# A change to a kernel

A Trainium2 kernel in raw Bass. Each change is traced through the code before it is run; then its result is given, and at the end why.

## The inputs

From the reference program:

~~~python
kernel_name = 'mk_early_fusion_d1_tok_img1024_r4_9833e4'
~~~

The reference program's inputs, by name, type and shape:

~~~text
x: float32 [32, 3, 96, 96]
txt: float32 [32, 32, 256]
L0_tok_W: float32 [768, 256]
L0_tok_b: float32 [256]
L0_tok_cls_token: float32 [1, 1, 256]
L0_tok_pos_embedding: float32 [1, 37, 256]
L0_tok_gamma: float32 [256]
L0_tok_beta: float32 [256]
L0_attn_Wq: float32 [256, 1024]
L0_attn_Wk: float32 [256, 1024]
L0_attn_Wv: float32 [256, 1024]
L0_attn_Wo: float32 [1024, 256]
L0_attn_rel_bias_table: float32 [32, 16]
L0_ffn_gate_w: float32 [256, 8]
L0_ffn_Wu: float32 [8, 256, 64]
L0_ffn_Wv: float32 [8, 256, 64]
L0_ffn_Wo: float32 [8, 64, 256]
~~~

## The kernel

This version passes the check below. Parts that the changes do not touch are left out, as marked.

~~~python
from contextlib import ExitStack
import numpy as np
import concourse.bass as bass
from concourse import mybir
F32 = mybir.dt.float32
F32R = mybir.dt.float32r
ALU = mybir.AluOpType
ACT = mybir.ActivationFunctionType
AX = mybir.AxisListType
P = 128
BATCH, CHAN, IMG, PATCH = 32, 3, 96, 16
SIDE = IMG // PATCH
NPATCH = SIDE * SIDE
NTOK = NPATCH + 1
NTXT = 32
S = NTOK + NTXT
SP = S + 1
D = 256
KD = D // P
PDIM = CHAN * PATCH * PATCH
KT = PDIM // P
HEADS, DH = 16, 64
PAIRS = HEADS // 2
HALF = PAIRS // 2
GB = 4
GROUPS = BATCH // GB
COLS = GB * SP
PCOLS = GB * NPATCH
E, R = 8, 64
FT = E * R // P
SLOTS = 2 * PAIRS
NREL = 2 * S - 1
BUCKETS = 32
EPS = 1e-5
SCALE = DH ** -0.5
PIECE = 768
TOP2_STEPS = 11
def fillers(n):
    return {
# ... lines 40 to 42 left out
        3: [("F", "tok", 0), ("B", "aback", 0)],
        4: [("F", "tok", 1), ("B", "aback", 1)],
        5: [("F", "tback", 0), ("F", "tback", 1)],
        6: [("B", "xb", 0), ("B", "xb", 1)],
        7: [("B", "logit", 0), ("B", "u", 0), ("B", "v", 0)],
        8: [("B", "u", 1), ("B", "v", 1)],
        9: [("B", "u", 2), ("B", "v", 2)],
        10: [("B", "u", 3), ("B", "v", 3), ("B", "wT", 0)],
        11: [("B", "mix", 0), ("B", "mix", 1), ("B", "mix", 2), ("B", "mix", 3)],
        12: [("F", "xf", 0), ("F", "xf", 1), ("B", "down", 0)],
        13: [("B", "down", 1)],
        14: [("B", "yback", 0), ("B", "yback", 1)],
        15: [("A", "woa", 0)],
    }.get(n, [])
def projections(n):
    if n % 2 == 0:
        return [("q", n // 2 + 2), ("k", n // 2 + 2)]
    return [("vback", (n + 1) // 2), ("vT", (n + 3) // 2)]
def exists(g, off):
    return not isinstance(g, int) or 0 <= g + off < GROUPS
def slot_jobs(g, n):
    off = {"F": 1, "A": 0, "B": -1}
    fill = [(k, i) for side, k, i in fillers(n) if exists(g, off[side])]
    proj = [(k, p) for k, p in projections(n) if exists(g, p // PAIRS)]
    return fill, proj
def body_jobs(g):
    return [j for n in range(SLOTS) for part in slot_jobs(g, n) for j in part]
SIDED = ("tok", "xf", "xb", "q", "k", "vback", "logit", "wT")
LOOP_FROM, LOOP_TO = 1, GROUPS - 1
BODY_LIST = {g: body_jobs(g) for g in range(-1, GROUPS + 1)}
BODY_BASE = {g: sum(len(BODY_LIST[b]) for b in range(-1, g)) for g in range(-1, GROUPS + 1)}
PER_BODY = len(BODY_LIST[LOOP_FROM])
SIDED_BASE = {g: sum(k in SIDED for b in range(-1, g) for k, _ in BODY_LIST[b]) for g in range(-1, GROUPS + 1)}
SIDED_PER_BODY = sum(k in SIDED for k, _ in BODY_LIST[LOOP_FROM])
assert PER_BODY % 2 == 0
class Job:
    def __init__(self, g, kind, i, off=0):
# ... lines 80 to 90 left out
        self.before = g * (PER_BODY // 2) + number // 2
        self.sided = g * SIDED_PER_BODY + sided
def projected(g, kind, p):
    early = p < (1 if kind == "vback" else 2)
    return Job(g, kind, p + PAIRS, -1) if early else Job(g, kind, p)
def alive(g, m):
    return not isinstance(g, int) or 0 <= SLOTS * g + m < SLOTS * GROUPS
def at_least(eng, semaphore, value):
    if not isinstance(value, int) or value > 0:
        eng.wait_ge(semaphore, value)
def build(nc, xp, txt, wtok, btok, cls, pos, gamma, beta, wqkv, wo, table, gatew, wup, wdown, onehot, out):
    with ExitStack() as ctx:
        def sb(name, shape, dt=F32):
            return ctx.enter_context(nc.sbuf_tensor(name, shape, dt))
        def pb(name):
            return ctx.enter_context(nc.psum_tensor(name, [P, 2, 512], F32))
        def sem(name):
            return ctx.enter_context(nc.semaphore(name))
        def pair_of(name, shape):
            return [sb(f"{name}_hi", shape, F32R), sb(f"{name}_lo", shape, F32R)]
# ... lines 111 to 122 left out
        gammab = sb("gammab", [NTOK, D])
        betab = sb("betab", [NTOK, D])
        gate_f = sb("gate_f", [P, KD, E])
        bias = sb("bias", [S, HEADS, S])
        x_raw = sb("x_raw", [P, KT, PCOLS])
        x_pix = sb("x_pix", [P, KT, 2, PCOLS], F32R)
        tok_a = sb("tok_a", [P, PCOLS])
        tokT = sb("tokT", [P, KD, GB * NTOK + NTXT])
        h_new = sb("h_new", [S, GB, D])
        h_mid = sb("h_mid", [S, GB, D])
        h_res = sb("h_res", [S, GB, D])
        xn = sb("xn", [S, GB, D])
        XT = pair_of("XT", [P, KD, GB, SP])
        XB = pair_of("XB", [P, KD, GB, SP])
        ln = {k: dict(st=sb(f"st_{k}", [S, GB, 6]), mv=sb(f"mv_{k}", [S, GB, 2]), ve=sb(f"ve_{k}", [S, GB]),
                      rs=sb(f"rs_{k}", [S, GB]), nm=sb(f"nm_{k}", [S, GB])) for k in ("tok", "front", "back")}
        Q = [pair_of(f"Q{i}", [P, GB, SP]) for i in range(2)]
        K = [sb(f"K{i}", [P, GB, 2, SP], F32R) for i in range(2)]
        vT = sb("vT", [P, GB, SP])
        V = [pair_of(f"V{i}", [S, GB, P]) for i in range(2)]
        prob = sb("prob", [S, 4, 4, S])
        mx = sb("mx", [S, 2, 4])
        sm = sb("sm", [S, 2, 4])
        rc = sb("rc", [S, 2, 4])
        PT = [sb(f"PT{i}", [S, 2, 2, 2, SP], F32R) for i in range(2)]
        ctx_a = sb("ctx_a", [P, 2, 2 * SP])
        ctx_f = sb("ctx_f", [P, 2, GB, SP])
# ... lines 150 to 152 left out
        logit = sb("logit", [S, GB, E])
# ... lines 154 to 161 left out
        wT = pair_of("wT", [E, GB, SP])
# ... lines 163 to 177 left out
        piece_split = sem("piece_split")
# ... lines 179 to 189 left out
        max_ready, shifted, exp_done, sum_ready, recip_ready, probs_ready = map(
            sem, ("max_ready", "shifted", "exp_done", "sum_ready", "recip_ready", "probs_ready"))
        probsT_done, probsT_hi, probsT_lo = map(sem, ("probsT_done", "probsT_hi", "probsT_lo"))
        ctx_done, ctx_a_ready, ctx_summed, ctx_hi, ctx_lo = map(sem, ("ctx_done", "ctx_a_ready", "ctx_summed", "ctx_hi", "ctx_lo"))
        x_loaded, x_hi, x_split, txt_loaded, mid_loaded, res_loaded, stored = map(
            sem, ("x_loaded", "x_hi", "x_split", "txt_loaded", "mid_loaded", "res_loaded", "stored"))
        tok_scaled, tok_gamma, tok_final = map(sem, ("tok_scaled", "tok_gamma", "tok_final"))
        ln_aggr, ln_var, ln_rstd, ln_shift, ln_out = ({k: sem(f"{nm}_{k}") for k in ln} for nm in (
            "ln_aggr", "ln_var", "ln_rstd", "ln_shift", "ln_out"))
        top2_step, logit_exp, gate_ready = map(sem, ("top2_step", "logit_exp", "gate_ready"))
        tanh_ready, s_hi, s_lo = map(sem, ("tanh_ready", "s_hi", "s_lo"))
        def part(w, *index):
            return [t[(slice(None), *index)] for t in w]
# ... lines 203 to 207 left out
        pieces = tok_pieces + qkv_pieces[:4]
        for a, b in zip(wo_pieces, qkv_pieces[4:7]):
            pieces += [a, b]
        pieces += qkv_pieces[7:] + up_pieces + down_pieces
        qkv_index = [2, 3, 4, 5, 7, 9, 11, 12]
        FIRST = 3
        split_slot = {(-1, 2): 3, (-1, 6): 4, (-1, 9): 5, (-1, 11): 6}
        split_slot.update({(0, n): 7 + n for n in range(len(pieces) - 7)})
        def staged(i):
            shape = pieces[i][1].shape
            v = stage[:, i % 2, 0:int(np.prod(shape[1:]))]
            if len(shape) == 3:
                return v.rearrange("p (a b) -> p a b", a=shape[1])
            return v.rearrange("p (a b c) -> p a b c", a=shape[1], b=shape[2])
        def images(ap):
            return ap.rearrange("p (b s) -> p b s", b=GB)
        def rows(ap):
            return ap.rearrange("p (b e) -> p b e", b=2)
        block = ctx.enter_context(nc.Block())
        @block.sync
        def _(sp):
            def load_piece(i):
                if i >= 2:
                    sp.wait_ge(piece_split, i - 1)
                sp.dma_start(staged(i), pieces[i][0]).then_inc(piece_loaded[i % 2], 16)
            def group_of(t, first, count):
                return t[first:first + count] if isinstance(first, int) else t[bass.ds(first, count)]
            def body(g):
                y_jobs = [Job(g, "yback", h) if exists(g, -1) else None for h in range(2)]
                value = {name: v if isinstance(v, int) else sp.snap(v) for name, v in (
                    ("x", g + 1), ("txt", g * GB + GB), ("out0", g * GB - GB), ("out1", g * GB + (2 - GB)),
                    ("split", g + 1), ("moved", g * 16 + 16), ("group", g + 2), ("stored", g * 32),
                    *((f"y{h}", job.before + 1) for h, job in enumerate(y_jobs) if job))}
                if exists(g, 1) and not (isinstance(g, int) and g < 0):
                    sp.wait_ge(x_split, value["split"])
                    sp.dma_start(x_raw[:], group_of(xp, value["x"], 1).rearrange("o p k n -> p (o k) n")).then_inc(x_loaded, 16)
                if exists(g, 1):
                    at_least(sp, mid_loaded, value["moved"])
                    sp.dma_start(h_new[NTOK:S, :, :],
                                 group_of(txt, value["txt"], GB).rearrange("b t e -> t b e")).then_inc(txt_loaded, 16)
                for i in {-1: range(3, 6), 0: range(7, len(pieces))}.get(g, []) if isinstance(g, int) else []:
                    load_piece(i)
                for h, job in enumerate(y_jobs):
                    if job:
                        sp.wait_ge(taken[job.bank], value[f"y{h}"])
                        sp.dma_start(group_of(out, value[f"out{h}"], 2).rearrange("b s e -> s b e"),
                                     y[:, 2 * h:2 * h + 2, :]).then_inc(stored, 16)
                if exists(g, 0):
                    at_least(sp, stored, value["stored"])
                    sp.wait_ge(mid_loaded, value["moved"])
                    sp.dma_start(h_res[:], h_mid[:]).then_inc(res_loaded, 16)
                if exists(g, 1):
                    sp.wait_ge(ln_out["front"], value["group"])
                    at_least(sp, res_loaded, value["moved"])
                    sp.dma_start(h_mid[:], h_new[:]).then_inc(mid_loaded, 16)
                if isinstance(g, int) and g == -1:
                    load_piece(6)
            sp.dma_start(x_raw[:], xp[0:1].rearrange("o p k n -> p (o k) n")).then_inc(x_loaded, 16)
            load_piece(0)
            load_piece(1)
            for dst, src in ((onehot_sb, onehot), (table_sb, table), (posb[:], pos), (h_res[0:1, 0, :], cls),
                             (h_res[1:NTOK, 0, :], btok.partition_broadcast(NPATCH)),
                             (gammab[:], gamma.partition_broadcast(NTOK)),
                             (betab[:], beta.partition_broadcast(NTOK)), (gate_f[:], gatew)):
                sp.dma_start(dst, src).then_inc(consts_loaded, 16)
            load_piece(2)
            body(-1)
            body(0)
            with sp.Fori(LOOP_FROM, LOOP_TO) as g:
                body(g)
            body(GROUPS - 1)
            body(GROUPS)
            sp.wait_ge(stored, 16 * 2 * GROUPS)
        @block.tensor
        def _(pe):
# ... lines 283 to 286 left out
            def wait_taken(*jobs, before=None):
                for job in {job.bank: job for job in jobs if not before or job.bank != before.bank}.values():
                    pe.wait_ge(taken[job.bank], job.before + 1)
# ... lines 290 to 362 left out
            def scores(g, m):
                p = m // 2
                if m % 2 == 0:
                    wait_taken(projected(g, "q", p), projected(g, "k", p))
                at_least(pe, scores_summed, g * SLOTS + m)
                for b in range(2):
                    img, at = 2 * (m % 2) + b, 256 * b
                    for h in range(2):
                        r = slice(DH * h, DH * h + DH)
                        pe.matmul(psS[0:S, h, at:at + 2 * SP], Q[p % 2][0][r, img, 0:S], K[p % 2][r, img, :, :],
                                  start=True, stop=False)
                        mm = pe.matmul(psS[0:S, h, at + SP:at + 2 * SP], Q[p % 2][1][r, img, 0:S],
                                       K[p % 2][r, img, 0, :], start=False, stop=True)
                mm.then_inc(scores_done, 1)
            def probs_transposed(g, m):
                pe.wait_ge(probs_ready, g * SLOTS + (m + 1))
                at_least(pe, probsT_lo, g * SLOTS + (m - 1))
                for b in range(2):
                    for h in range(2):
                        at = SP * (2 * b + h)
                        mm = pe.transpose(psT[0:S, m % 2, at:at + S], prob[:, m % 4, 2 * h + b, :], ident[0:S, 0:S])
                mm.then_inc(probsT_done, 1)
# ... lines 385 to 397 left out
            def body(g):
                static = isinstance(g, int)
                for n in range(SLOTS):
                    fill, proj = slot_jobs(g, n)
                    if alive(g, n + 2):
                        scores(g, n + 2)
                    for kind, i in fill[:1]:
                        dense(g, kind, i)
                    if alive(g, n):
                        probs_transposed(g, n)
                    for kind, i in fill[1:]:
                        dense(g, kind, i)
                    if alive(g, n - 1):
                        context(g, n - 1)
                    for kind, i in proj:
                        if static and g < 1 and kind == "q" and PAIRS * g + i < PAIRS:
                            pe.wait_ge(piece_split, qkv_index[i % PAIRS] + 1)
                        dense(g, kind, i)
# ... lines 416 to 435 left out
        def _(act):
            def piece(i):
                act.wait_ge(piece_loaded[i % 2], 16 * (i // 2 + 1))
                act.copy(pieces[i][1], staged(i)).then_inc(piece_hi, 1)
            def dense(g, kind, i):
                if kind in ("tback", "wob", "aback", "yback", "v", "mix"):
                    return
                job = Job(g, kind, i)
                ps = psD[:, job.bank, :]
                act.wait_ge(dense_done, job.number + 1)
                if kind == "tok":
                    if i == 1:
                        last = Job(g, "tok", 0)
                        act.wait_ge(taken[last.bank], last.before + 1)
                    act.copy(tok_a[:], ps[:, 0:PCOLS]).then_inc(side_a, 1)
                elif kind in ("xf", "xb"):
                    act.copy((XT if kind == "xf" else XB)[0][:, i, :, 0:S],
                             images(ps[:, 0:COLS])[:, :, 0:S]).then_inc(side_a, 1)
                elif kind == "q":
                    at_least(act, scores_done, g * SLOTS + (2 * i - 2))
                    act.copy(Q[i % 2][0][:, :, :], images(ps[:, 0:COLS])).then_inc(side_a, 1)
                elif kind == "k":
                    act.copy(K[i % 2][:, :, 0, :], images(ps[:, 0:COLS])).then_inc(side_a, 1)
                elif kind == "vT":
                    act.copy(vT[:, :, :], images(ps[:, 0:COLS])).then_inc(taken[job.bank], 1)
                elif kind == "vback":
                    at_least(act, ctx_done, g * SLOTS + (2 * i - 2))
                    act.copy(V[i % 2][0][:, :, :], images(ps[0:S, :])).then_inc(side_a, 1)
                elif kind == "woa":
                    act.copy(wo_part[:, i, :], ps[:, 0:COLS]).then_inc(taken[job.bank], 1)
                elif kind == "down":
                    act.copy(aT[:, i, :, :], images(ps[:, 0:COLS])).then_inc(taken[job.bank], 1)
                elif kind == "logit":
                    act.copy(logit_a[:], images(ps[0:S, 0:2 * E * GB])[:, :, 0:E]).then_inc(side_a, 1)
                elif kind == "u":
                    if i > 0:
                        last = Job(g, "u", i - 1)
                        act.wait_ge(taken[last.bank], last.before + 1)
                    act.activation(th[:], ps[:, 0:COLS], ACT.Tanh, scale=0.5).then_inc(tanh_ready, 1)
                elif kind == "wT":
                    act.copy(wT[0][:, :, 0:S], images(ps[0:E, 0:COLS])[:, :, 0:S]).then_inc(side_a, 1)
            def normalise(g, kind, off, src):
                act.wait_ge(ln_shift[kind], g + (off + 1))
                for b in range(GB):
                    last = act.activation(xn[:, b, :], src[:, b, :], ACT.Identity,
                                          bias=ln[kind]["nm"][:, b:b + 1], scale=ln[kind]["rs"][:, b:b + 1])
                last.then_inc(ln_out[kind], 1)
            def body(g):
                static = isinstance(g, int)
                for n in range(SLOTS):
                    fill, proj = slot_jobs(g, n)
                    if alive(g, n + 2):
                        m = n + 2
                        act.wait_ge(scores_done, g * SLOTS + (m + 1))
                        act.activation(prob[:, m % 4, :, :],
                                       psS[0:S, :, :].rearrange("p h (b c) -> p (h b) c", b=2)[:, :, 0:S],
                                       ACT.Copy, scale=SCALE).then_inc(scores_a, 1)
                    if alive(g, n + 1):
                        m = n + 1
                        act.wait_ge(shifted, g * SLOTS + (m + 1))
                        act.activation(prob[:, m % 4, :, :], prob[:, m % 4, :, :], ACT.Exp).then_inc(exp_done, 1)
                    for kind, i in fill[:1]:
                        dense(g, kind, i)
                    if alive(g, n):
                        m = n
                        act.wait_ge(probsT_done, g * SLOTS + (m + 1))
                        at_least(act, ctx_done, g * SLOTS + (m - 1))
                        act.copy(PT[m % 2][:, :, 0, :, 0:S],
                                 psT[0:S, m % 2, 0:4 * SP].rearrange("p (b h c) -> p b h c", b=2, h=2)[:, :, :, 0:S])\
                           .then_inc(probsT_hi, 1)
                    for kind, i in fill[1:]:
                        dense(g, kind, i)
                    if n == 9 and exists(g, -1):
                        act.wait_ge(top2_step, g * TOP2_STEPS + (5 - TOP2_STEPS))
                        act.activation(gate[:], gate[:], ACT.Exp).then_inc(logit_exp, 1)
                    if alive(g, n - 1):
                        m = n - 1
                        act.wait_ge(ctx_done, g * SLOTS + (m + 1))
                        at_least(act, ctx_summed, g * SLOTS + m)
                        act.copy(ctx_a[:, :, :], psC[:, :, 0:2 * SP]).then_inc(ctx_a_ready, 1)
                    for kind, i in proj:
                        dense(g, kind, i)
                    if n == 2 and exists(g, 1):
                        act.wait_ge(x_loaded, g * 16 + 32)
                        act.copy(x_pix[:, :, 0, :], x_raw[:, :, :]).then_inc(x_hi, 1)
                    if n == 5 and exists(g, -1):
                        normalise(g, "back", -1, h_res)
                    if n == 11 and exists(g, 1):
                        normalise(g, "front", 1, h_new)
                    if n == 11 and exists(g, -1):
                        for t in range(FT):
                            job = Job(g, "mix", t)
                            act.wait_ge(taken[job.bank], job.before + 1)
                            act.copy(sT[0][:, t, :], act_f[:, t, :]).then_inc(s_hi, 1)
                    if n % 2 == 0 and alive(g, n - 1):
                        m = n - 1
                        p = (m // 2) % PAIRS
                        act.wait_ge(ctx_summed, g * SLOTS + (m + 1))
                        act.copy(ctxT[0][:, p, :], ctx_f[:, p % 2, :, :].rearrange("p b s -> p (b s)")).then_inc(ctx_hi, 1)
                    if static and (g, n) in split_slot:
                        piece(split_slot[g, n])
# ... lines 537 to 551 left out
        def _(dve):
            def lo_part(lo, full, hi):
                return dve.tensor_tensor(lo, full, hi.bitcast(F32), ALU.subtract)
            def piece(i):
                dve.wait_ge(piece_hi, i + 1)
                lo_part(pieces[i][2], staged(i), pieces[i][1]).then_inc(piece_split, 1)
            def dense(g, kind, i):
# ... lines 559 to 574 left out
                elif kind in ("xf", "xb"):
                    X = XT if kind == "xf" else XB
# ... lines 577 to 609 left out
            def statistics(g, kind, off, src, n_rows):
                t = ln[kind]
                for b in range(GB):
                    dve.bn_stats(t["st"][0:n_rows, b, :], src[0:n_rows, b, :])
                dve.drain()
                for b in range(GB):
                    last = dve.bn_aggr(t["mv"][0:n_rows, b, :], t["st"][0:n_rows, b, :])
                last.then_inc(ln_aggr[kind], 1)
                dve.wait_ge(ln_aggr[kind], g + (off + 1))
                dve.tensor_scalar(t["ve"][0:n_rows, :], t["mv"][0:n_rows, :, 1], EPS, None, ALU.add).then_inc(ln_var[kind], 1)
            def shift_of(g, kind, off):
                t = ln[kind]
                dve.wait_ge(ln_rstd[kind], g + (off + 1))
                dve.scalar_tensor_tensor(t["nm"][:, :], t["mv"][:, :, 0], -1.0, t["rs"][:, :],
                                         ALU.mult, ALU.mult).then_inc(ln_shift[kind], 1)
            def top2(g, part_no):
                def step(k):
                    dve.wait_ge(top2_step, g * TOP2_STEPS + (k - TOP2_STEPS))
                four = (S, GB, E, E)
                if part_no == 0:
                    job = Job(g, "logit", 0)
                    dve.wait_ge(taken[job.bank], job.before + 1)
                    of_e = logit[:].unsqueeze(3).to_broadcast(four)
                    of_other = logit[:].unsqueeze(2).to_broadcast(four)
                    dve.tensor_tensor(above[:], of_other, of_e, ALU.is_gt).then_inc(top2_step, 1)
                    dve.tensor_tensor(same[:], of_other, of_e, ALU.is_equal).then_inc(top2_step, 1)
                    dve.tensor_reduce(top[:], logit[:], AX.X, ALU.max).then_inc(top2_step, 1)
                    step(2)
                    dve.tensor_tensor(same[:].rearrange("p b e f -> p b (e f)"), same[:].rearrange("p b e f -> p b (e f)"),
                                      earlier[0:S].rearrange("p e f -> p (e f)").unsqueeze(1).to_broadcast((S, GB, E * E)),
                                      ALU.mult).then_inc(top2_step, 1)
                    step(3)
                    dve.tensor_tensor(gate[:], logit[:], top[:].unsqueeze(2).to_broadcast((S, GB, E)),
                                      ALU.subtract).then_inc(top2_step, 1)
                    step(4)
                    dve.tensor_tensor(above[:], above[:], same[:], ALU.add).then_inc(top2_step, 1)
                    step(6)
                    dve.tensor_reduce(rank[:], above[:], AX.X, ALU.add).then_inc(top2_step, 1)
                    step(7)
                    dve.tensor_scalar(keep[:], rank[:], 1.5, None, ALU.is_lt).then_inc(top2_step, 1)
                else:
                    step(8)
                    dve.wait_ge(logit_exp, g + 0)
                    dve.tensor_tensor(gate[:], gate[:], keep[:], ALU.mult).then_inc(top2_step, 1)
                    step(9)
                    dve.tensor_reduce(wsum[:], gate[:], AX.X, ALU.add).then_inc(top2_step, 1)
                    step(10)
                    dve.reciprocal(wrec[:], wsum[:]).then_inc(top2_step, 1)
                    step(11)
                    dve.scalar_tensor_tensor(gate[:], gate[:], 0.5, wrec[:].unsqueeze(2).to_broadcast((S, GB, E)),
                                             ALU.mult, ALU.mult).then_inc(gate_ready, 1)
            def body(g):
                static = isinstance(g, int)
                for n in range(SLOTS):
                    fill, proj = slot_jobs(g, n)
                    for kind, i in fill[:1]:
                        dense(g, kind, i)
                    if alive(g, n + 1):
                        m = n + 1
                        dve.wait_ge(exp_done, g * SLOTS + (m + 1))
                        dve.tensor_reduce(sm[:, m % 2, :], prob[:, m % 4, :, :], AX.X, ALU.add).then_inc(sum_ready, 1)
                        dve.wait_ge(sum_ready, g * SLOTS + (m + 1))
                        dve.reciprocal(rc[:, m % 2, :], sm[:, m % 2, :]).then_inc(recip_ready, 1)
                    if alive(g, n + 2):
                        m = n + 2
                        dve.wait_ge(bias_added, g * SLOTS + (m + 1))
                        dve.scalar_tensor_tensor(
                            prob[:, m % 4, :, :],
                            psS[0:S, :, :].rearrange("p h (b c) -> p (h b) c", b=2)[:, :, SP:SP + S],
# ... lines 679 to 682 left out
                        lo_part(PT[m % 2][:, :, 1, :, 0:S],
                                psT[0:S, m % 2, 0:4 * SP].rearrange("p (b h c) -> p b h c", b=2, h=2)[:, :, :, 0:S],
                                PT[m % 2][:, :, 0, :, 0:S]).then_inc(probsT_lo, 1)
                    if alive(g, n + 2):
                        m = n + 2
                        dve.wait_ge(scores_summed, g * SLOTS + (m + 1))
                        dve.tensor_reduce(mx[:, m % 2, :], prob[:, m % 4, :, :], AX.X, ALU.max).then_inc(max_ready, 1)
                    for kind, i in fill[1:]:
                        dense(g, kind, i)
                    if n == 5 and exists(g, -1):
                        shift_of(g, "back", -1)
                    if n == 11 and exists(g, 1):
                        shift_of(g, "front", 1)
                    if alive(g, n - 1):
                        m = n - 1
                        p, img = (m // 2) % PAIRS, 2 * (m % 2)
# ... lines 699 to 708 left out
                    if exists(g, -1):
                        if n == 4:
                            last = Job(g, "aback", 1)
                            dve.wait_ge(taken[last.bank], last.before + 1)
                            statistics(g, "back", -1, h_res, S)
                        if n == 8:
                            top2(g, 0)
                        if n == 9:
                            top2(g, 1)
                    if exists(g, 1):
                        if n == 2:
                            dve.wait_ge(x_hi, g + 2)
                            lo_part(x_pix[:, :, 1, :], x_raw[:, :, :], x_pix[:, :, 0, :]).then_inc(x_split, 1)
                        if n == 6:
                            last = Job(g, "tback", 1)
                            dve.wait_ge(taken[last.bank], last.before + 1)
                            statistics(g, "tok", 1, h_new, NTOK)
                        if n == 7:
                            t = ln["tok"]
                            dve.wait_ge(ln_rstd["tok"], g + 2)
                            for b in range(GB):
                                last = dve.tensor_scalar(h_new[0:NTOK, b, :], h_new[0:NTOK, b, :], t["mv"][0:NTOK, b, 0:1],
                                                         t["rs"][0:NTOK, b:b + 1], ALU.subtract, ALU.mult)
                            last.then_inc(tok_scaled, 1)
                        if n == 10:
                            dve.wait_ge(tok_final, g * 2 + 4)
                            dve.wait_ge(txt_loaded, g * 16 + 32)
                            statistics(g, "front", 1, h_new, S)
                    if static and (g, n) in split_slot:
# ... lines 738 to 761 left out
        def _(pool):
            def power(g, kind, off, n_rows):
                t = ln[kind]
                pool.wait_ge(ln_var[kind], g + (off + 1))
                pool.tensor_tensor(t["rs"][0:n_rows, :], t["ve"][0:n_rows, :], minus_half[0:n_rows, :],
                                   ALU.pow).then_inc(ln_rstd[kind], 1)
            def affine(g, i):
                half = h_new[0:NTOK, 2 * i:2 * i + 2, :]
                pool.tensor_tensor(half, half, gammab[:].unsqueeze(1).to_broadcast((NTOK, 2, D)), ALU.mult)\
                    .then_inc(tok_gamma, 1)
                pool.wait_ge(tok_gamma, g * 2 + (3 + i))
                pool.tensor_tensor(half, half, betab[:].unsqueeze(1).to_broadcast((NTOK, 2, D)), ALU.add)\
                    .then_inc(tok_final, 1)
            def body(g):
                for n in range(SLOTS):
                    if alive(g, n + 1):
                        m = n + 1
                        pool.wait_ge(max_ready, g * SLOTS + (m + 1))
                        pr = prob[:, m % 4, :, :]
                        pool.tensor_tensor(pr, pr, mx[:, m % 2, :].unsqueeze(2).to_broadcast((S, 4, S)),
                                           ALU.subtract).then_inc(shifted, 1)
                    if alive(g, n + 2):
                        m = n + 2
                        p = (m // 2) % PAIRS
                        pool.wait_ge(scores_a, g * SLOTS + (m + 1))
                        pr = prob[:, m % 4, :, :].rearrange("p (h b) k -> p h b k", h=2)
                        pool.tensor_tensor(pr, pr, bias[:, 2 * p:2 * p + 2, :].unsqueeze(2).to_broadcast((S, 2, 2, S)),
                                           ALU.add).then_inc(bias_added, 1)
                    if alive(g, n + 1):
                        m = n + 1
                        pool.wait_ge(recip_ready, g * SLOTS + (m + 1))
                        pr = prob[:, m % 4, :, :]
                        pool.tensor_tensor(pr, pr, rc[:, m % 2, :].unsqueeze(2).to_broadcast((S, 4, S)),
                                           ALU.mult).then_inc(probs_ready, 1)
                    if n % 2 == 0 and alive(g, n - 1):
                        m = n - 1
                        p = (m // 2) % PAIRS
                        pool.wait_ge(ctx_hi, g * PAIRS + (m // 2 + 1))
                        pool.tensor_tensor(ctxT[1][:, p, :], ctx_f[:, p % 2, :, :].rearrange("p b s -> p (b s)"),
                                           ctxT[0][:, p, :].bitcast(F32), ALU.subtract).then_inc(ctx_lo, 1)
                    if n == 4 and exists(g, -1):
                        power(g, "back", -1, S)
                    if n == 6 and exists(g, 1):
                        power(g, "tok", 1, NTOK)
                    if n in (8, 9) and exists(g, 1):
                        pool.wait_ge(tok_scaled, g + 2)
                        affine(g, n - 8)
                    if n == 10 and exists(g, 1):
                        power(g, "front", 1, S)
                    if n == 11 and exists(g, -1):
                        for t in range(FT):
                            pool.wait_ge(s_hi, g * FT + (t + 1 - FT))
                            pool.tensor_tensor(sT[1][:, t, :], act_f[:, t, :], sT[0][:, t, :].bitcast(F32),
                                               ALU.subtract).then_inc(s_lo, 1)
# ... lines 816 to 846 left out
def kernel(**inputs):
# ... lines 848 to 873 left out
    args = [nc.dram_tensor(k, v.shape, F32, kind="ExternalInput").ap() for k, v in arrays.items()]
    out = nc.dram_tensor("out", (BATCH, S, D), F32, kind="ExternalOutput").ap()
# ... lines 876 to 879 left out
~~~

## The check

Each version is built for the chip and then run in the instruction-level simulator with its race detector on. The run must end, and the outputs must be finite and agree with the reference within bounds. A version can fail by a data race, a semaphore race, a deadlock, NaN or inf, wrong values, a read of memory that it has not written, or a refusal by the build. The simulator fills memory that was never written with NaN and refuses most reads of bytes that still belong to an earlier tile.

## Change 1, to the kernel above

~~~diff
--- before.py
+++ after.py
@@ -43,21 +43,20 @@
         3: [("F", "tok", 0), ("B", "aback", 0)],
         4: [("F", "tok", 1), ("B", "aback", 1)],
         5: [("F", "tback", 0), ("F", "tback", 1)],
-        6: [("B", "xb", 0), ("B", "xb", 1)],
-        7: [("B", "logit", 0), ("B", "u", 0), ("B", "v", 0)],
-        8: [("B", "u", 1), ("B", "v", 1)],
-        9: [("B", "u", 2), ("B", "v", 2)],
-        10: [("B", "u", 3), ("B", "v", 3), ("B", "wT", 0)],
-        11: [("B", "mix", 0), ("B", "mix", 1), ("B", "mix", 2), ("B", "mix", 3)],
-        12: [("F", "xf", 0), ("F", "xf", 1), ("B", "down", 0)],
-        13: [("B", "down", 1)],
-        14: [("B", "yback", 0), ("B", "yback", 1)],
-        15: [("A", "woa", 0)],
+        7: [("B", "xb", 0), ("B", "xb", 1)],
+        8: [("B", "logit", 0), ("B", "u", 0), ("B", "v", 0)],
+        9: [("B", "u", 1), ("B", "v", 1)],
+        10: [("B", "u", 2), ("B", "v", 2)],
+        11: [("B", "u", 3), ("B", "v", 3), ("B", "wT", 0), ("F", "xf", 0), ("F", "xf", 1)],
+        12: [("A", "woa", 0), ("B", "mix", 0), ("B", "mix", 1), ("B", "mix", 2), ("B", "mix", 3)],
+        13: [("B", "down", 0)],
+        14: [("B", "down", 1)],
+        15: [("B", "yback", 0), ("B", "yback", 1)],
     }.get(n, [])
 def projections(n):
-    if n % 2 == 0:
-        return [("q", n // 2 + 2), ("k", n // 2 + 2)]
-    return [("vback", (n + 1) // 2), ("vT", (n + 3) // 2)]
+    if n % 2 == 1:
+        return [("q", (n + 5) // 2), ("k", (n + 5) // 2)]
+    return [("vback", (n + 2) // 2), ("vT", (n + 4) // 2)]
 def exists(g, off):
     return not isinstance(g, int) or 0 <= g + off < GROUPS
 def slot_jobs(g, n):
@@ -91,7 +90,7 @@
         self.before = g * (PER_BODY // 2) + number // 2
         self.sided = g * SIDED_PER_BODY + sided
 def projected(g, kind, p):
-    early = p < (1 if kind == "vback" else 2)
+    early = p < {"q": 3, "k": 3, "vT": 2, "vback": 1}[kind]
     return Job(g, kind, p + PAIRS, -1) if early else Job(g, kind, p)
 def alive(g, m):
     return not isinstance(g, int) or 0 <= SLOTS * g + m < SLOTS * GROUPS
@@ -141,9 +140,9 @@
         vT = sb("vT", [P, GB, SP])
         V = [pair_of(f"V{i}", [S, GB, P]) for i in range(2)]
         prob = sb("prob", [S, 4, 4, S])
-        mx = sb("mx", [S, 2, 4])
-        sm = sb("sm", [S, 2, 4])
-        rc = sb("rc", [S, 2, 4])
+        mx = sb("mx", [S, 4, 4])
+        sm = sb("sm", [S, 4, 4])
+        rc = sb("rc", [S, 4, 4])
         PT = [sb(f"PT{i}", [S, 2, 2, 2, SP], F32R) for i in range(2)]
         ctx_a = sb("ctx_a", [P, 2, 2 * SP])
         ctx_f = sb("ctx_f", [P, 2, GB, SP])
@@ -193,7 +192,7 @@
         ctx_done, ctx_a_ready, ctx_summed, ctx_hi, ctx_lo = map(sem, ("ctx_done", "ctx_a_ready", "ctx_summed", "ctx_hi", "ctx_lo"))
         x_loaded, x_hi, x_split, txt_loaded, mid_loaded, res_loaded, stored = map(
             sem, ("x_loaded", "x_hi", "x_split", "txt_loaded", "mid_loaded", "res_loaded", "stored"))
-        tok_scaled, tok_gamma, tok_final = map(sem, ("tok_scaled", "tok_gamma", "tok_final"))
+        tok_gamma, tok_final = map(sem, ("tok_gamma", "tok_final"))
         ln_aggr, ln_var, ln_rstd, ln_shift, ln_out = ({k: sem(f"{nm}_{k}") for k in ln} for nm in (
             "ln_aggr", "ln_var", "ln_rstd", "ln_shift", "ln_out"))
         top2_step, logit_exp, gate_ready = map(sem, ("top2_step", "logit_exp", "gate_ready"))
@@ -210,6 +209,7 @@
             pieces += [a, b]
         pieces += qkv_pieces[7:] + up_pieces + down_pieces
         qkv_index = [2, 3, 4, 5, 7, 9, 11, 12]
+        wo_index = 8
         FIRST = 3
         split_slot = {(-1, 2): 3, (-1, 6): 4, (-1, 9): 5, (-1, 11): 6}
         split_slot.update({(0, n): 7 + n for n in range(len(pieces) - 7)})
@@ -232,36 +232,37 @@
                 sp.dma_start(staged(i), pieces[i][0]).then_inc(piece_loaded[i % 2], 16)
             def group_of(t, first, count):
                 return t[first:first + count] if isinstance(first, int) else t[bass.ds(first, count)]
-            def body(g):
-                y_jobs = [Job(g, "yback", h) if exists(g, -1) else None for h in range(2)]
+            def moves(g):
+                y_jobs = [Job(g, "yback", h, -1) if exists(g, -2) else None for h in range(2)]
                 value = {name: v if isinstance(v, int) else sp.snap(v) for name, v in (
-                    ("x", g + 1), ("txt", g * GB + GB), ("out0", g * GB - GB), ("out1", g * GB + (2 - GB)),
-                    ("split", g + 1), ("moved", g * 16 + 16), ("group", g + 2), ("stored", g * 32),
+                    ("x", g + 1), ("txt", g * GB + GB), ("out0", g * GB - 2 * GB), ("out1", g * GB + (2 - 2 * GB)),
+                    ("group", g + 1), ("loaded", g * 16), ("moved", g * 16 + 16), ("stored", g * 32 - 32),
                     *((f"y{h}", job.before + 1) for h, job in enumerate(y_jobs) if job))}
+                early, late = {-1: (range(0), range(3, 7)), 0: (range(7, 9), range(9, len(pieces)))}.get(
+                    g if isinstance(g, int) else None, (range(0), range(0)))
                 if exists(g, 1) and not (isinstance(g, int) and g < 0):
-                    sp.wait_ge(x_split, value["split"])
+                    sp.wait_ge(x_split, value["group"])
                     sp.dma_start(x_raw[:], group_of(xp, value["x"], 1).rearrange("o p k n -> p (o k) n")).then_inc(x_loaded, 16)
-                if exists(g, 1):
-                    at_least(sp, mid_loaded, value["moved"])
-                    sp.dma_start(h_new[NTOK:S, :, :],
-                                 group_of(txt, value["txt"], GB).rearrange("b t e -> t b e")).then_inc(txt_loaded, 16)
-                for i in {-1: range(3, 6), 0: range(7, len(pieces))}.get(g, []) if isinstance(g, int) else []:
+                for i in early:
                     load_piece(i)
                 for h, job in enumerate(y_jobs):
                     if job:
                         sp.wait_ge(taken[job.bank], value[f"y{h}"])
                         sp.dma_start(group_of(out, value[f"out{h}"], 2).rearrange("b s e -> s b e"),
                                      y[:, 2 * h:2 * h + 2, :]).then_inc(stored, 16)
+                if exists(g, -1):
+                    at_least(sp, stored, value["stored"])
+                    sp.dma_start(h_res[:], h_mid[:]).then_inc(res_loaded, 16)
                 if exists(g, 0):
-                    at_least(sp, stored, value["stored"])
-                    sp.wait_ge(mid_loaded, value["moved"])
-                    sp.dma_start(h_res[:], h_mid[:]).then_inc(res_loaded, 16)
+                    at_least(sp, res_loaded, value["loaded"])
+                    sp.wait_ge(ln_out["front"], value["group"])
+                    sp.dma_start(h_mid[:], h_new[:]).then_inc(mid_loaded, 16)
                 if exists(g, 1):
-                    sp.wait_ge(ln_out["front"], value["group"])
-                    at_least(sp, res_loaded, value["moved"])
-                    sp.dma_start(h_mid[:], h_new[:]).then_inc(mid_loaded, 16)
-                if isinstance(g, int) and g == -1:
-                    load_piece(6)
+                    at_least(sp, mid_loaded, value["moved"])
+                    sp.dma_start(h_new[NTOK:S, :, :],
+                                 group_of(txt, value["txt"], GB).rearrange("b t e -> t b e")).then_inc(txt_loaded, 16)
+                for i in late:
+                    load_piece(i)
             sp.dma_start(x_raw[:], xp[0:1].rearrange("o p k n -> p (o k) n")).then_inc(x_loaded, 16)
             load_piece(0)
             load_piece(1)
@@ -271,12 +272,12 @@
                              (betab[:], beta.partition_broadcast(NTOK)), (gate_f[:], gatew)):
                 sp.dma_start(dst, src).then_inc(consts_loaded, 16)
             load_piece(2)
-            body(-1)
-            body(0)
-            with sp.Fori(LOOP_FROM, LOOP_TO) as g:
-                body(g)
-            body(GROUPS - 1)
-            body(GROUPS)
+            for g in range(-1, LOOP_FROM + 1):
+                moves(g)
+            with sp.Fori(LOOP_FROM + 1, LOOP_TO) as g:
+                moves(g)
+            for g in range(LOOP_TO, GROUPS + 2):
+                moves(g)
             sp.wait_ge(stored, 16 * 2 * GROUPS)
         @block.tensor
         def _(pe):
@@ -399,9 +400,11 @@
                 static = isinstance(g, int)
                 for n in range(SLOTS):
                     fill, proj = slot_jobs(g, n)
-                    if alive(g, n + 2):
-                        scores(g, n + 2)
+                    if alive(g, n + 3):
+                        scores(g, n + 3)
                     for kind, i in fill[:1]:
+                        if static and (g, kind) == (0, "woa"):
+                            pe.wait_ge(piece_split, wo_index + 1)
                         dense(g, kind, i)
                     if alive(g, n):
                         probs_transposed(g, n)
@@ -462,6 +465,8 @@
                     at_least(act, ctx_done, g * SLOTS + (2 * i - 2))
                     act.copy(V[i % 2][0][:, :, :], images(ps[0:S, :])).then_inc(side_a, 1)
                 elif kind == "woa":
+                    if isinstance(g, int) and g == 0 and i == 0:
+                        act.wait_ge(piece_split, len(pieces))
                     act.copy(wo_part[:, i, :], ps[:, 0:COLS]).then_inc(taken[job.bank], 1)
                 elif kind == "down":
                     act.copy(aT[:, i, :, :], images(ps[:, 0:COLS])).then_inc(taken[job.bank], 1)
@@ -484,14 +489,14 @@
                 static = isinstance(g, int)
                 for n in range(SLOTS):
                     fill, proj = slot_jobs(g, n)
-                    if alive(g, n + 2):
-                        m = n + 2
+                    if alive(g, n + 3):
+                        m = n + 3
                         act.wait_ge(scores_done, g * SLOTS + (m + 1))
                         act.activation(prob[:, m % 4, :, :],
                                        psS[0:S, :, :].rearrange("p h (b c) -> p (h b) c", b=2)[:, :, 0:S],
                                        ACT.Copy, scale=SCALE).then_inc(scores_a, 1)
-                    if alive(g, n + 1):
-                        m = n + 1
+                    if alive(g, n + 2):
+                        m = n + 2
                         act.wait_ge(shifted, g * SLOTS + (m + 1))
                         act.activation(prob[:, m % 4, :, :], prob[:, m % 4, :, :], ACT.Exp).then_inc(exp_done, 1)
                     for kind, i in fill[:1]:
@@ -505,7 +510,7 @@
                            .then_inc(probsT_hi, 1)
                     for kind, i in fill[1:]:
                         dense(g, kind, i)
-                    if n == 9 and exists(g, -1):
+                    if n == 10 and exists(g, -1):
                         act.wait_ge(top2_step, g * TOP2_STEPS + (5 - TOP2_STEPS))
                         act.activation(gate[:], gate[:], ACT.Exp).then_inc(logit_exp, 1)
                     if alive(g, n - 1):
@@ -515,14 +520,14 @@
                         act.copy(ctx_a[:, :, :], psC[:, :, 0:2 * SP]).then_inc(ctx_a_ready, 1)
                     for kind, i in proj:
                         dense(g, kind, i)
-                    if n == 2 and exists(g, 1):
+                    if n == 0 and exists(g, 1):
                         act.wait_ge(x_loaded, g * 16 + 32)
                         act.copy(x_pix[:, :, 0, :], x_raw[:, :, :]).then_inc(x_hi, 1)
-                    if n == 5 and exists(g, -1):
+                    if n == 6 and exists(g, -1):
                         normalise(g, "back", -1, h_res)
-                    if n == 11 and exists(g, 1):
+                    if n == 10 and exists(g, 1):
                         normalise(g, "front", 1, h_new)
-                    if n == 11 and exists(g, -1):
+                    if n == 12 and exists(g, -1):
                         for t in range(FT):
                             job = Job(g, "mix", t)
                             act.wait_ge(taken[job.bank], job.before + 1)
@@ -662,16 +667,22 @@
                 static = isinstance(g, int)
                 for n in range(SLOTS):
                     fill, proj = slot_jobs(g, n)
+                    if n == 6 and exists(g, -1):
+                        shift_of(g, "back", -1)
+                    if n == 10 and exists(g, 1):
+                        shift_of(g, "front", 1)
+                    if alive(g, n + 2):
+                        m = n + 2
+                        dve.wait_ge(exp_done, g * SLOTS + (m + 1))
+                        dve.tensor_reduce(sm[:, m % 4, :], prob[:, m % 4, :, :], AX.X, ALU.add).then_inc(sum_ready, 1)
                     for kind, i in fill[:1]:
                         dense(g, kind, i)
-                    if alive(g, n + 1):
-                        m = n + 1
-                        dve.wait_ge(exp_done, g * SLOTS + (m + 1))
-                        dve.tensor_reduce(sm[:, m % 2, :], prob[:, m % 4, :, :], AX.X, ALU.add).then_inc(sum_ready, 1)
-                        dve.wait_ge(sum_ready, g * SLOTS + (m + 1))
-                        dve.reciprocal(rc[:, m % 2, :], sm[:, m % 2, :]).then_inc(recip_ready, 1)
                     if alive(g, n + 2):
                         m = n + 2
+                        dve.wait_ge(sum_ready, g * SLOTS + (m + 1))
+                        dve.reciprocal(rc[:, m % 4, :], sm[:, m % 4, :]).then_inc(recip_ready, 1)
+                    if alive(g, n + 3):
+                        m = n + 3
                         dve.wait_ge(bias_added, g * SLOTS + (m + 1))
                         dve.scalar_tensor_tensor(
                             prob[:, m % 4, :, :],
@@ -683,16 +694,12 @@
                         lo_part(PT[m % 2][:, :, 1, :, 0:S],
                                 psT[0:S, m % 2, 0:4 * SP].rearrange("p (b h c) -> p b h c", b=2, h=2)[:, :, :, 0:S],
                                 PT[m % 2][:, :, 0, :, 0:S]).then_inc(probsT_lo, 1)
-                    if alive(g, n + 2):
-                        m = n + 2
+                    if alive(g, n + 3):
+                        m = n + 3
                         dve.wait_ge(scores_summed, g * SLOTS + (m + 1))
-                        dve.tensor_reduce(mx[:, m % 2, :], prob[:, m % 4, :, :], AX.X, ALU.max).then_inc(max_ready, 1)
+                        dve.tensor_reduce(mx[:, m % 4, :], prob[:, m % 4, :, :], AX.X, ALU.max).then_inc(max_ready, 1)
                     for kind, i in fill[1:]:
                         dense(g, kind, i)
-                    if n == 5 and exists(g, -1):
-                        shift_of(g, "back", -1)
-                    if n == 11 and exists(g, 1):
-                        shift_of(g, "front", 1)
                     if alive(g, n - 1):
                         m = n - 1
                         p, img = (m // 2) % PAIRS, 2 * (m % 2)
@@ -711,27 +718,31 @@
                             last = Job(g, "aback", 1)
                             dve.wait_ge(taken[last.bank], last.before + 1)
                             statistics(g, "back", -1, h_res, S)
-                        if n == 8:
+                        if n == 9:
                             top2(g, 0)
-                        if n == 9:
+                        if n == 10:
                             top2(g, 1)
                     if exists(g, 1):
-                        if n == 2:
-                            dve.wait_ge(x_hi, g + 2)
-                            lo_part(x_pix[:, :, 1, :], x_raw[:, :, :], x_pix[:, :, 0, :]).then_inc(x_split, 1)
-                        if n == 6:
+                        if n == 5:
                             last = Job(g, "tback", 1)
                             dve.wait_ge(taken[last.bank], last.before + 1)
                             statistics(g, "tok", 1, h_new, NTOK)
+                        if n == 6:
+                            t = ln["tok"]
+                            for b in range(GB):
+                                last = dve.scalar_tensor_tensor(h_new[0:NTOK, b, :], h_new[0:NTOK, b, :],
+                                                                t["mv"][0:NTOK, b, 0:1], gammab[:], ALU.subtract, ALU.mult)
+                            last.then_inc(tok_gamma, 1)
                         if n == 7:
                             t = ln["tok"]
                             dve.wait_ge(ln_rstd["tok"], g + 2)
+                            dve.wait_ge(tok_gamma, g + 2)
                             for b in range(GB):
-                                last = dve.tensor_scalar(h_new[0:NTOK, b, :], h_new[0:NTOK, b, :], t["mv"][0:NTOK, b, 0:1],
-                                                         t["rs"][0:NTOK, b:b + 1], ALU.subtract, ALU.mult)
-                            last.then_inc(tok_scaled, 1)
-                        if n == 10:
-                            dve.wait_ge(tok_final, g * 2 + 4)
+                                last = dve.scalar_tensor_tensor(h_new[0:NTOK, b, :], h_new[0:NTOK, b, :],
+                                                                t["rs"][0:NTOK, b:b + 1], betab[:], ALU.mult, ALU.add)
+                            last.then_inc(tok_final, 1)
+                        if n == 8:
+                            dve.wait_ge(tok_final, g + 2)
                             dve.wait_ge(txt_loaded, g * 16 + 32)
                             statistics(g, "front", 1, h_new, S)
                     if static and (g, n) in split_slot:
@@ -765,23 +776,16 @@
                 pool.wait_ge(ln_var[kind], g + (off + 1))
                 pool.tensor_tensor(t["rs"][0:n_rows, :], t["ve"][0:n_rows, :], minus_half[0:n_rows, :],
                                    ALU.pow).then_inc(ln_rstd[kind], 1)
-            def affine(g, i):
-                half = h_new[0:NTOK, 2 * i:2 * i + 2, :]
-                pool.tensor_tensor(half, half, gammab[:].unsqueeze(1).to_broadcast((NTOK, 2, D)), ALU.mult)\
-                    .then_inc(tok_gamma, 1)
-                pool.wait_ge(tok_gamma, g * 2 + (3 + i))
-                pool.tensor_tensor(half, half, betab[:].unsqueeze(1).to_broadcast((NTOK, 2, D)), ALU.add)\
-                    .then_inc(tok_final, 1)
             def body(g):
                 for n in range(SLOTS):
-                    if alive(g, n + 1):
-                        m = n + 1
+                    if alive(g, n + 2):
+                        m = n + 2
                         pool.wait_ge(max_ready, g * SLOTS + (m + 1))
                         pr = prob[:, m % 4, :, :]
-                        pool.tensor_tensor(pr, pr, mx[:, m % 2, :].unsqueeze(2).to_broadcast((S, 4, S)),
+                        pool.tensor_tensor(pr, pr, mx[:, m % 4, :].unsqueeze(2).to_broadcast((S, 4, S)),
                                            ALU.subtract).then_inc(shifted, 1)
-                    if alive(g, n + 2):
-                        m = n + 2
+                    if alive(g, n + 3):
+                        m = n + 3
                         p = (m // 2) % PAIRS
                         pool.wait_ge(scores_a, g * SLOTS + (m + 1))
                         pr = prob[:, m % 4, :, :].rearrange("p (h b) k -> p h b k", h=2)
@@ -791,7 +795,7 @@
                         m = n + 1
                         pool.wait_ge(recip_ready, g * SLOTS + (m + 1))
                         pr = prob[:, m % 4, :, :]
-                        pool.tensor_tensor(pr, pr, rc[:, m % 2, :].unsqueeze(2).to_broadcast((S, 4, S)),
+                        pool.tensor_tensor(pr, pr, rc[:, m % 4, :].unsqueeze(2).to_broadcast((S, 4, S)),
                                            ALU.mult).then_inc(probs_ready, 1)
                     if n % 2 == 0 and alive(g, n - 1):
                         m = n - 1
@@ -799,16 +803,17 @@
                         pool.wait_ge(ctx_hi, g * PAIRS + (m // 2 + 1))
                         pool.tensor_tensor(ctxT[1][:, p, :], ctx_f[:, p % 2, :, :].rearrange("p b s -> p (b s)"),
                                            ctxT[0][:, p, :].bitcast(F32), ALU.subtract).then_inc(ctx_lo, 1)
-                    if n == 4 and exists(g, -1):
+                    if n == 1 and exists(g, 1):
+                        pool.wait_ge(x_hi, g + 2)
+                        pool.tensor_tensor(x_pix[:, :, 1, :], x_raw[:, :, :], x_pix[:, :, 0, :].bitcast(F32),
+                                           ALU.subtract).then_inc(x_split, 1)
+                    if n == 5 and exists(g, -1):
                         power(g, "back", -1, S)
                     if n == 6 and exists(g, 1):
                         power(g, "tok", 1, NTOK)
-                    if n in (8, 9) and exists(g, 1):
-                        pool.wait_ge(tok_scaled, g + 2)
-                        affine(g, n - 8)
-                    if n == 10 and exists(g, 1):
+                    if n == 9 and exists(g, 1):
                         power(g, "front", 1, S)
-                    if n == 11 and exists(g, -1):
+                    if n == 12 and exists(g, -1):
                         for t in range(FT):
                             pool.wait_ge(s_hi, g * FT + (t + 1 - FT))
                             pool.tensor_tensor(sT[1][:, t, :], act_f[:, t, :], sT[0][:, t, :].bitcast(F32),
~~~

### Trace

1. Hunks in order.
- `fillers`/`projections`: xb, logit, u/v, mix, down and yback move one slot later or so; xf goes to 11, woa to 12; q/k go to odd slots, vback/vT to even ones. PSUM `psD` job numbers move.
- `projected`: the early limits become q 3, k 3, vT 2, vback 1.
- `mx`, `sm`, `rc`: two slots become four.
- `tok_scaled` goes; `wo_index = 8` arrives.
- SP: `body` becomes `moves`, with y stores one trip later, `h_res` loaded for group g-1, and new waits and piece order; Fori runs 2..6.
- PE, ACT, DVE, Pool: scores lead by 3 instead of 2; woa waits; shift, statistics and top2 move; the token affine goes from Pool to DVE; the x split goes from DVE to Pool.

2. Does `prob[:, m % 4]` survive a lead of three? In slot n ACT writes m=n+3, the buffer of m=n-1. Its last reader is `probs_transposed(n-1)`, issued on PE in slot n-1, before `scores(n+3)`. ACT waits `scores_done >= g*SLOTS+m+1`. The Trainium skill's TensorE page states that matmuls complete in program order, and a transpose is a matmul, so that count covers the read.

3. Are `mx`, `sm`, `rc` safe? `rc` for m is written in DVE slot m-2 and read by Pool in slot m-1. Its next write, m+4, follows `exp_done` of m+4, which follows Pool's `shifted` of m+4 in slot m+2, behind the read. `mx` of m is read in Pool slot m-2; its rewrite is in DVE slot m+1, after later `exp_done` counts. `reciprocal` waits `sum_ready`. Closed.

4. Does the score chain cycle? Slot n: PE scores n+3 needs `scores_summed` of n+2 (DVE slot n-1); ACT copies; Pool subtracts n+2 with the max from DVE slot n-1; ACT exps; DVE sums, then waits Pool's bias of n+3; Pool's probs n+1 use the reciprocal of DVE slot n-1. Transposes of n use probs made in Pool slot n-1. No backward edge.

5. Are projections early enough? q8, q9, q10 fall in slots 11, 13, 15. Scores 16 and 18 run in slots 13 and 15, and score 4 in slot 1 of the next body. `projected` maps p<3 to the former body. The Q overwrite for i waits `scores_done >= 2i-2`, while q i is in slot 2i-5 and score 2i-3 was in slot 2i-6. vback i in slot 2i-2 needs context 2i-3, issued earlier in that slot. vT7 is in slot 10, before xf in 11 replaces XT. The inner waits of PE `dense` and `context` are left out.

6. Weights: q8..q10 at g=-1 want pieces 2, 3, 4; pieces 3 and 4 split at (-1,2) and (-1,6). In body 0, q4..q7 want 7, 9, 11, 12, split at (0,0), (0,2), (0,4), (0,5), before slots 3, 5, 7, 9. `moves(0)` loads 7 and 8 early, the rest after `mid_loaded >= 16`, which needs only body -1. The woa wait on all pieces is behind slots that do not need woa. No hang.

7. LayerNorm move: DVE's gamma step reads `mv` after `ln_aggr` was waited on in slot 5; slot 7 waits `ln_rstd` and `tok_gamma >= g+2`; slot 8 waits `tok_final >= g+2`. One increment per body gives g+2. Pool power tok is in slot 6 after DVE slot 5, front in 9 after 8, and shift in DVE slot 10. `xn` is rewritten by front in slot 10 after xb's copies in slot 7. The new operands are SBUF with matching shapes.

8. x split on Pool: it waits `x_hi >= g+2`, and all operands are SBUF. The reload in `moves(g)` waits `x_split >= g+1`, body g-1's count. ACT waits `x_loaded >= 16g+32`. Closed.

9. top2 in slots 9 and 10, the ACT exp in slot 10, wT in 11, mix in 12, down in 13 and 14, yback in 15: each producer is a slot ahead or earlier in the same one; the `sT` copies in slot 12 wait for the mix `taken` counts.

10. SP copies: who orders `h_res[:], h_mid[:]` after `h_mid[:], h_new[:]`? The former explicit line `sp.wait_ge(mid_loaded, value["moved"])` before the `h_res` copy is removed. For moves(1), moves(0) ended with `at_least(sp, mid_loaded, 16)` in `if exists(g, 1)`. For a middle trip g=4, moves(3) waited for 64. For g=7, moves(6) waited for 112.

11. The last trips. moves(7): `exists(7, 1)` is false. It waits `res_loaded >= 112`, `ln_out >= 8`, and starts `h_mid <- h_new` (`mid_loaded` to 128). The block holding the `mid_loaded` wait is skipped. moves(8): it waits body 7's yback, stores y, waits `stored >= 224`, then starts `h_res <- h_mid` because `exists(8, -1)` is true. No printed wait anywhere asks for `mid_loaded` 128.

12. Might `stored >= 224` stand in? It counts y stores issued later on the same queue. The Trainium skill's DMA page says completion is not FIFO per issuing engine, and that a DMA reading what an earlier one wrote must wait on that earlier DMA's semaphore. The same page makes a semaphore write land behind earlier writes of its own SDMA engine. Since 69 partitions give few engines on both copies, the chip may well come out right. That is no wait on the producer, however. Body 7 has no F job, so its tback, the natural other waiter, does not exist. The remaining DVE lines are left out, but a job absent from body 7 cannot supply it.

13. The WAR side holds: moves(g) waits `res_loaded >= 16g` before refilling `h_mid`. `y` and `h_res` reuse follow `taken` and `stored`.

14. Weighing: the pipeline shift closes everywhere printed. The one fault is at the tail, the copy from `h_mid` in moves(8) with its producer's semaphore unwaited. Values would likely be right because much time passes, so the expected failure is an unordered write and read of `h_mid`. The doubt is whether the indirect engine order counts with the detector.

Verdict before the run: it fails with a data race (chance of passing: 30 in 100).

### Result

The version failed with a semaphore race.

~~~text
SemaphoreRace: The program ends on core 0 but no engine of the core is ordered after these semaphore increments. Wait for each on core 0 before the program ends (a plain Pool drain also waits for Pool's own DMAs):
  semaphore $140 mid_loaded: SP (I-176) (incremented it to 128)
~~~

## Trying a fix

Step 12 found it, with steps 10 and 11: `mid_loaded` reaching 128 is the increment of `moves(7)`, unwaited before the `h_res` copy of `moves(8)`. A repair must put that wait at the reader, so that it holds for every trip.

~~~diff
--- before.py
+++ after.py
@@ -253,4 +253,5 @@
                 if exists(g, -1):
                     at_least(sp, stored, value["stored"])
+                    sp.wait_ge(mid_loaded, value["loaded"])
                     sp.dma_start(h_res[:], h_mid[:]).then_inc(res_loaded, 16)
                 if exists(g, 0):
~~~

`value["loaded"]` is 16g: 16 in `moves(1)` and 128 in `moves(8)`, exactly the count of the preceding trip's `h_mid` copy. That orders SP after the last increment and the read after its write. Earlier trips already waited for the same count, so no deadlock is added. The remaining risk is a second fault in left-out lines that the first report hid; the trace found none, so passing is likely. Chance of passing: 88 in 100.

The patched version passed the check.

The run confirms that the count is now met and that no further fault shows; the patched version was not run on a chip. It cures the fault: the last `h_res` copy waits for the write that it reads. Nothing is given up, since in the earlier trips the wait repeats one already made. Moving `at_least(sp, mid_loaded, value["moved"])` from under `exists(g, 1)` to the end of the `exists(g, 0)` block would also mend it, so the wait need not stand at the reader, as the try said it must.

## Why change 1 failed

By the message, some engine must be ordered after the DMA's increment of `mid_loaded` to 128 when the program ends. The old `body(7)` met this by waiting, under `exists(g, 0)`, for the `h_mid` copy that `body(6)` had started.

On a chip the effect is unclear. By the Trainium skill's DMA page, k is 3 for 69 rows; if both the `h_mid` copy and the y stores split so, strongly ordered increments would put the full `stored` count behind the `h_mid` writes.

The trace in hindsight. Steps 10 to 12 found the place. Step 14 misjudged the kind: "the expected failure is an unordered write and read of `h_mid`". It took the missing wait only as a memory hazard and never asked whether the increment itself goes unmet at the end, though after `moves(9)` only `sp.wait_ge(stored, 16 * 2 * GROUPS)` follows.

Step 6 closed "No hang" with too little support. ACT's `act.wait_ge(piece_split, len(pieces))` stands at slot 12 of body 0, while pieces are split at `(0, n)` for `range(len(pieces) - 7)`. It is safe only if the last split comes before slot 12, so `len(pieces)` must be at most 19, a count that the step did not form. The patched version keeps that wait and runs to its end, so the conclusion was true.

To carry over. When a change regroups DMA trips under different `exists` guards, count each semaphore's last increment and find the wait that reaches that value, or another wait that orders an engine after it; in this checker a DMA's increment that no engine is ordered after when the program ends fails as a semaphore race, even where the data may be in order.
